# A change to a kernel

A Trainium2 kernel in Tile for eight cores. Each change is traced through the code before it is run; then its result is given, and at the end why.

## The inputs

From the reference program:

~~~python
kernel_name = 'mk_cond_seq_d2_seqx_r2_2882f8'
~~~

The reference program's inputs, by name, type and shape, before any split over the cores:

~~~text
x: bfloat16 [2, 2048, 512]
cond_1024: bfloat16 [2, 512]
L0_cond_w_scale: bfloat16 [512, 512]
L0_cond_w_offset: bfloat16 [512, 512]
L0_cond_wq: bfloat16 [512, 512]
L0_cond_wk: bfloat16 [512, 512]
L0_cond_wv: bfloat16 [512, 512]
L0_cond_wo: bfloat16 [512, 512]
L0_cond_mlp_ln_scale: bfloat16 [512]
L0_cond_w1: bfloat16 [512, 2048]
L0_cond_w2: bfloat16 [2048, 512]
L1_cond_attention_weights: bfloat16 [512, 16]
L1_cond_temperature: bfloat16 [1, 1, 16]
L1_cond_values: bfloat16 [512, 16, 64]
L1_cond_operator: bfloat16 [1024, 512]
L1_cond_ff1: bfloat16 [1024, 512]
L1_cond_ff1_bias: bfloat16 [1, 1, 512]
L1_cond_ff2: bfloat16 [512, 512]
L1_cond_ff2_bias: bfloat16 [1, 1, 512]
L1_cond_ln_gamma: bfloat16 [512]
L1_cond_ln_beta: bfloat16 [512]
~~~

## The kernel

This version passes the check below. Parts that the changes do not touch are left out, as marked.

~~~python
import numpy as np
import concourse.bass as bass
from concourse import mybir
dt = mybir.dt
F32, F16, BF16, I32 = dt.float32, dt.float16, dt.bfloat16, dt.int32
AF = mybir.ActivationFunctionType
ALU = mybir.AluOpType
AX = mybir.AxisListType
PSUM = bass.MemoryType.PSUM
GROUPS = [list(range(8))]
DELTA = 70.0
QSCALE = float(1.0 / np.sqrt(512.0))
GELU_C = float(np.sqrt(2.0 / np.pi))
def input_shard_spec():
    b = ("core_a",)
    h = ("core_b", "hbm")
    return {
        "x": (b, None, None),
        "cond_1024": (b, None),
        "L0_cond_wq": (None, h),
        "L0_cond_wk": (None, h),
        "L0_cond_wv": (None, h),
        "L1_cond_operator": (("core_a", "core_b", "hbm"), None),
    }
def _tables():
    f16 = np.float16
    inv = 10000.0 ** (-np.arange(0, 32, 2, dtype=np.float64) / 32)
    pos = (np.arange(4)[:, None, None] * 128 + np.arange(4)[None, :, None] * 512
           + np.arange(128)[None, None, :]).reshape(-1)
    grid = inv[:, None] * pos[None, :].astype(np.float64)
    cos = np.tile(np.repeat(np.cos(grid), 2, axis=0), (4, 1))
    sin = np.tile(np.repeat(np.sin(grid), 2, axis=0), (4, 1))
    cs = np.stack([cos, sin], axis=1).astype(f16)
    ident = np.eye(128, dtype=f16)
# ... lines 35 to 44 left out
    for h in range(16):
        sel[h, 64 * h:64 * h + 64] = 1.0
    percore = np.zeros((8, 128, 512 + 16), np.float32)
    for r in range(8):
        percore[r, :, :512] = (r % 4) * 512 + 1 + np.arange(512)
        for s in range(8):
            same = s // 4 == r // 4
            percore[r, :, 512 + s] = 1.0 if same and s < r else 0.0
            percore[r, :, 520 + s] = 0.0 if same else -3.0e38
    return cs, c16, sel, percore
class Window:
    def __init__(self, start, end, steps):
        self.start, self.end, self.steps, self.pos = start, end, steps, 0
    def emit(self, hs):
        n = len(self.steps)
        if hs >= self.end:
            due = n
        elif hs < self.start:
            due = 0
        else:
            due = min(n, int(np.ceil(n * (hs + 1 - self.start) / (self.end - self.start))))
        while self.pos < due:
            self.pos += 1
            self.steps[self.pos - 1]()
def kernel(tc, ins, outs):
    nc = tc.nc
    out = outs[0]
    V, S, G, T, SY = nc.vector, nc.scalar, nc.gpsimd, nc.tensor, nc.sync
    cs_t, c16, sel, percore = _tables()
    cs_d, c16_d = nc.inline_tensor(cs_t, "cs_t"), nc.inline_tensor(c16, "c16_t")
    sel_d, pc_d = nc.inline_tensor(sel, "sel_t"), nc.inline_tensor(percore, "pc_t")
    with (
        tc.sbuf_pool(name="w", bufs=1) as wp,
        tc.sbuf_pool(name="act", bufs=1) as ap,
        tc.sbuf_pool(name="tmp", bufs=2) as tp,
        tc.sbuf_pool(name="pt", bufs=3) as ptp,
        tc.tile_pool(name="ps_s", bufs=2, space=PSUM) as pss,
        tc.tile_pool(name="ps_y", bufs=1, space=PSUM) as psy,
        tc.tile_pool(name="ps_m", bufs=2, space=PSUM) as psm,
    ):
        def mps(dtype=F32):
            return psm.tile([128, 512], dtype, tag="m", name="m_ps")
        xr = ins["x"][0].rearrange("(r c p) d -> c p r d", r=4, c=4, p=128)
        xall = ap.tile([128, 4, 4, 512], BF16, name="xall", tag="xt")
        xt = [xall[:, tb] for tb in range(4)]
        for tb in range(4):
            SY.dma_start(out=xt[tb], in_=xr[tb])
        condT = wp.tile([128, 4], BF16, name="condT")
        S.dma_start(out=condT[:], in_=ins["cond_1024"][0].rearrange("(t p) -> p t", p=128))
        wso = wp.tile([128, 8, 512], BF16, name="wso", tag="wso")
        S.dma_start(out=wso[:, 0:4, :], in_=ins["L0_cond_w_scale"].rearrange("(t p) n -> p t n", p=128))
        S.dma_start(out=wso[:, 4:8, :], in_=ins["L0_cond_w_offset"].rearrange("(t p) n -> p t n", p=128))
        wqkv = wp.tile([128, 4, 384], BF16, name="wqkv", tag="wqkv")
        for i, n in enumerate(("k", "q", "v")):
            S.dma_start(out=wqkv[:, :, 128 * i:128 * i + 128],
                        in_=ins["L0_cond_w" + n].rearrange("(t p) n -> p t n", p=128))
        c16s = wp.tile([128, 1024], F16, name="c16s")
        G.dma_start(out=c16s[:], in_=c16_d[:])
        ident, rot, tri = c16s[:, 0:128], c16s[:, 128:256], c16s[:, 256:512]
        ind = c16s[0:4, 512:1024]
        css = wp.tile([128, 2, 2048], F16, name="css", tag="cs")
        for tb in range(4):
            G.dma_start(out=css[:, :, 512 * tb:512 * tb + 512], in_=cs_d[:, :, 512 * tb:512 * tb + 512])
        def loadw(ap_, shape, name, tag=None):
            t = wp.tile(shape, BF16, name=name, **({"tag": tag} if tag else {}))
            SY.dma_start(out=t[:], in_=ap_.rearrange("(t p) n -> p t n", p=128))
            return t
        def small_loads():
            d = {}
            pid = SY.partition_id()
            d["xo"] = ap.tile([128, 4, 512], BF16, name="xo")
            SY.dma_start(out=d["xo"][:], in_=ins["x"][0, bass.ds((pid % 4) * 512, 512), :]
                         .rearrange("(t p) d -> p t d", p=128))
            d["wo"] = loadw(ins["L0_cond_wo"], [128, 4, 512], "wo")
            d["w1"] = loadw(ins["L0_cond_w1"], [128, 4, 2048], "w1", "w1")
            d["w2"] = loadw(ins["L0_cond_w2"], [128, 16, 512], "w2", "w2")
            d["aw"] = loadw(ins["L1_cond_attention_weights"], [128, 4, 16], "aw")
            d["val"] = loadw(ins["L1_cond_values"].rearrange("d h k -> d (h k)"), [128, 4, 1024], "val", "cs")
            d["ff1"] = loadw(ins["L1_cond_ff1"], [128, 8, 512], "ff1", "wso")
            d["ff2"] = loadw(ins["L1_cond_ff2"], [128, 4, 512], "ff2")
            d["pcs"] = wp.tile([128, 528], F32, name="pcs")
            SY.dma_start(out=d["pcs"][:], in_=pc_d[bass.ds(pid, 1)].rearrange("a p f -> (a p) f"))
            d["sels"] = wp.tile([16, 1024], F16, name="sels")
            SY.dma_start(out=d["sels"][:], in_=sel_d[:])
            def colvec(ap1, n, name):
                t = wp.tile([128, n], BF16, name=name)
                SY.dma_start(out=t[:], in_=ap1.rearrange("(t p) -> p t", p=128))
                f = wp.tile([128, n], F32, name=name + "f")
                G.tensor_copy(out=f[:], in_=t[:])
                return f
            d["lnsc"] = colvec(ins["L0_cond_mlp_ln_scale"], 4, "lnsc")
            d["f1b"] = colvec(ins["L1_cond_ff1_bias"][0, 0], 4, "f1b")
            tmpb = wp.tile([16, 1], BF16, name="tmpb")
            SY.dma_start(out=tmpb[:], in_=ins["L1_cond_temperature"][0, 0].rearrange("(p o) -> p o", o=1))
            d["tempf"] = wp.tile([16, 1], F32, name="tempf")
            G.tensor_copy(out=d["tempf"][:], in_=tmpb[:])
            rows = wp.tile([128, 3, 512], BF16, name="rows", tag="wqkv")
            def rowvec(ap1, i):
                SY.dma_start(out=rows[:, i, :], in_=ap1.rearrange("(o n) -> o n", o=1).broadcast_to([128, 512]))
                return rows[:, i, :]
            d["f2b"] = rowvec(ins["L1_cond_ff2_bias"][0, 0], 0)
            d["gam"] = rowvec(ins["L1_cond_ln_gamma"], 1)
            d["bet"] = rowvec(ins["L1_cond_ln_beta"], 2)
            d["opT"] = wp.tile([128, 4, 128], BF16, name="opT")
            SY.dma_start_transpose(out=d["opT"][:], in_=ins["L1_cond_operator"][:, :])
            return d
        ones = wp.tile([128, 32], BF16, name="ones")
        V.memset(ones[:], 1.0)
        eps6 = wp.tile([128, 1], F32, name="eps6")
        V.memset(eps6[:], 1e-6)
        kp = ap.tile([128, 2, 2048], F16, name="kp", tag="kp")
        for hh in range(2):
            G.memset(kp[64 * hh + 32:64 * hh + 33, :, :], 1.0)
        qp = [ap.tile([128, 2, 512], F16, name=f"qp{j}", tag=f"qp{j}") for j in range(4)]
        ysend = [ap.tile([128, 8, 128], F16, name=f"ysend{j}") for j in range(2)] * 2
        yrecv = [ap.tile([128, 8, 128], F16, name=f"yrecv{j}") for j in range(4)]
        k16 = ap.tile([128, 2048], F16, name="k16")
        q16 = ap.tile([128, 2048], F16, name="q16")
        v16 = ap.tile([128, 16, 128], BF16, name="v16")
        def rsqrt_newton(dst, var, n, eps, its=2):
            v = tp.tile([128, n], F32, name="nw_v")
            i = tp.tile([128, n], I32, name="nw_i")
            a = tp.tile([128, n], F32, name="nw_a")
            V.tensor_scalar(v[:], var, eps, None, op0=ALU.add)
            V.tensor_single_scalar(i[:], v[:].bitcast(I32), 1, op=ALU.logical_shift_right)
            V.tensor_scalar(dst.bitcast(I32), i[:], -1, 1597463007, op0=ALU.mult, op1=ALU.add)
            for _ in range(its):
                V.tensor_tensor(out=a[:], in0=dst, in1=dst, op=ALU.mult)
                V.tensor_tensor(out=a[:], in0=a[:], in1=v[:], op=ALU.mult)
                V.tensor_scalar(a[:], a[:], -0.5, 1.5, op0=ALU.mult, op1=ALU.add)
                V.tensor_tensor(out=dst, in0=dst, in1=a[:], op=ALU.mult)
        xn, xnT = {}, {}
        def ln_dve_stats(tb):
            st = tp.tile([128, 4, 6], F32, name="st")
            mv = tp.tile([128, 4, 2], F32, name="mv")
            rstd = tp.tile([128, 4], F32, name="rstd")
            def stat(t):
                V.bn_stats(out=st[:, t, :], in_=xt[tb][:, t, :])
                V.bn_aggr(out=mv[:, t, :], in_=st[:, t, :])
            def fin():
                rsqrt_newton(rstd[:], mv[:, :, 1], 4, 1e-5)
                xn[tb] = tp.tile([128, 4, 512], F16, name="xn", tag="g4")
            def apply(t):
                V.tensor_scalar(xn[tb][:, t, :], xt[tb][:, t, :], mv[:, t, 0:1], rstd[:, t:t + 1],
                                op0=ALU.subtract, op1=ALU.mult)
            return ([lambda t=t: stat(t) for t in range(4)] + [fin]
                    + [lambda t=t: apply(t) for t in range(4)])
        def ln_act_stats(tb):
            sx = tp.tile([128, 4], F32, name="sx")
            sxx = tp.tile([128, 4], F32, name="sxx")
            mean = tp.tile([128, 4], F32, name="mean")
            m2 = tp.tile([128, 4], F32, name="m2")
            var = tp.tile([128, 4], F32, name="var")
            rstd = tp.tile([128, 4], F32, name="rstd")
            nmr = tp.tile([128, 4], F32, name="nmr")
            for t in range(4):
                junk = tp.tile([128, 512], BF16, name="junk", tag="h2")
                S.activation(junk[:], xt[tb][:, t, :], AF.Copy, accum_out=sx[:, t:t + 1])
                S.activation(junk[:], xt[tb][:, t, :], AF.Square, accum_out=sxx[:, t:t + 1])
            V.tensor_scalar(mean[:], sx[:], 1.0 / 512, None, op0=ALU.mult)
            V.tensor_tensor(out=m2[:], in0=mean[:], in1=mean[:], op=ALU.mult)
            V.scalar_tensor_tensor(out=var[:], in0=sxx[:], scalar=1.0 / 512, in1=m2[:], op0=ALU.mult, op1=ALU.subtract)
            rsqrt_newton(rstd[:], var[:], 4, 1e-5)
            V.scalar_tensor_tensor(out=nmr[:], in0=mean[:], scalar=-1.0, in1=rstd[:], op0=ALU.mult, op1=ALU.mult)
            xn[tb] = tp.tile([128, 4, 512], F16, name="xn", tag="g4")
            for t in range(4):
                S.activation(xn[tb][:, t, :], xt[tb][:, t, :], AF.Identity, scale=rstd[:, t:t + 1], bias=nmr[:, t:t + 1])
        def xbar(tb):
            xnT[tb] = tp.tile([128, 4, 512], F16, name="xnT")
            for t in range(4):
                SY.dma_start_transpose(out=xnT[tb][:, :, 128 * t:128 * t + 128], in_=xn[tb][:, t, :])
        for f in ln_dve_stats(0):
            f()
        xnT[0] = tp.tile([128, 4, 512], F16, name="xnT")
        for d in range(4):
            tps = mps(F16)
            for t in range(4):
                T.transpose(tps[:, 128 * t:128 * t + 128], xn[0][:, t, 128 * d:128 * d + 128], ident)
            if d % 2:
                V.tensor_copy(out=xnT[0][:, d, :], in_=tps[:])
            else:
                S.copy(xnT[0][:, d, :], tps[:])
        so_ps = mps()
        for i in range(2):
            for m in range(4):
                for k in range(4):
                    T.matmul(so_ps[:, 4 * i + m:4 * i + m + 1], lhsT=wso[:, 4 * i + k, 128 * m:128 * m + 128],
                             rhs=condT[:, k:k + 1], start=(k == 0), stop=(k == 3))
        so = wp.tile([128, 8], F32, name="so")
        V.tensor_copy(out=so[:], in_=so_ps[:, 0:8])
        off16 = wp.tile([128, 4, 1], F16, name="off16")
        V.tensor_copy(out=off16[:, :, 0], in_=so_ps[:, 4:8])
        w16 = wp.tile([128, 4, 384], F16, name="w16")
# ... lines 238 to 244 left out
        for k in range(4):
            T.matmul(ob_ps[:, 0:128], lhsT=off16[:, k, :].broadcast_to([128, 128]), rhs=wqkv[:, k, 256:384],
                     start=(k == 0), stop=(k == 3))
        ob = wp.tile([128, 2], F32, name="ob")
        V.tensor_copy(out=ob[:, 0:1], in_=ob_ps[:, 128:129])
        V.tensor_scalar(ob[:, 1:2], ob_ps[:, 129:130], QSCALE, None, op0=ALU.mult)
        obv = wp.tile([128, 128], F32, name="obv")
        V.tensor_copy(out=obv[:], in_=ob_ps[:, 0:128])
        def qkv(tb, early=False):
            blk = slice(512 * tb, 512 * tb + 512)
            raw = {}
            st = []
            def proj(i):
                ps = mps()
                for k in range(4):
                    T.matmul(ps[:], lhsT=w16[:, k, 128 * i:128 * i + 128], rhs=xnT[tb][:, k, :],
                             start=(k == 0), stop=(k == 3))
                raw[i] = tp.tile([128, 512], F16, name="raw", tag="u0")
                if early:
                    S.activation(raw[i][:], ps[:], AF.Identity, scale=QSCALE if i else 1.0, bias=ob[:, i:i + 1])
                else:
                    V.tensor_scalar(raw[i][:], ps[:], QSCALE if i else 1.0, ob[:, i:i + 1], op0=ALU.mult, op1=ALU.add)
            def rope(i):
                ps = mps()
                T.matmul(ps[:], lhsT=rot, rhs=raw[i][:], start=True, stop=True)
                t1 = tp.tile([128, 512], F16, name="t1", tag="u1")
                t2 = tp.tile([128, 512], F16, name="t2", tag="u2")
                (V if early else G).tensor_tensor(out=t1[:], in0=raw[i][:], in1=css[:, 0, blk], op=ALU.mult)
                V.tensor_tensor(out=t2[:], in0=ps[:], in1=css[:, 1, blk], op=ALU.mult)
                dst = q16 if i else k16
                V.tensor_tensor(out=dst[:, blk], in0=t1[:], in1=t2[:], op=ALU.add)
            def pad(i, h):
                hh, p = h % 2, h // 2
                if i:
                    G.tensor_copy(out=qp[tb][64 * hh:64 * hh + 32, p, :], in_=q16[32 * h:32 * h + 32, blk])
                else:
                    G.tensor_copy(out=kp[64 * hh:64 * hh + 32, p, blk], in_=k16[32 * h:32 * h + 32, blk])
            vps = {}
            def vproj(t0):
                if t0 == 0:
                    vps[0] = mps()
                for t in (t0, t0 + 1):
                    for k in range(4):
                        T.matmul(vps[0][:, 128 * t:128 * t + 128], lhsT=xnT[tb][:, k, 128 * t:128 * t + 128],
                                 rhs=w16[:, k, 256:384], start=(k == 0), stop=(k == 3))
            def vout():
                V.tensor_tensor(out=v16[:, 4 * tb:4 * tb + 4, :], in0=vps[0][:].rearrange("p (a b) -> p a b", a=4),
                                in1=obv[:].rearrange("p (o b) -> p o b", o=1).broadcast_to([128, 4, 128]), op=ALU.add)
            st = [lambda: proj(0), lambda: proj(1), lambda: rope(0), lambda: rope(1)]
            st += [lambda h=h: pad(0, h) for h in range(4)]
            st += [lambda: vproj(0), lambda: vproj(2), vout]
            st += [lambda h=h: pad(1, h) for h in range(4)]
            return st
        def rowmax(j):
            mx = tp.tile([128, 4, 4], F32, name="mx")
            cn = tp.tile([128, 4, 4], F16, name="cn")
            def one(r, h):
                ps = mps()
                hs = slice(32 * h, 32 * h + 32)
                T.matmul(ps[:], lhsT=q16[hs, 512 * j + 128 * r:512 * j + 128 * r + 128], rhs=k16[hs, 0:512],
                         start=True, stop=True)
                V.reduce_max(mx[:, r, h:h + 1], ps[:], axis=AX.X)
            def fin():
                V.tensor_scalar(cn[:], mx[:], -1.0, -DELTA, op0=ALU.mult, op1=ALU.add)
                ps = mps()
                for r in range(4):
                    T.matmul(ps[0:4, 128 * r:128 * r + 128], lhsT=cn[:, r, :], rhs=ident, start=True, stop=True)
                crow = tp.tile([4, 512], F16, name="crow", tag="h2T")
                V.tensor_copy(out=crow[:], in_=ps[0:4, :])
                for h in range(4):
                    hh, p = h % 2, h // 2
                    SY.dma_start(out=qp[j][64 * hh + 32:64 * hh + 33, p, :], in_=crow[h:h + 1, :])
            return [lambda r=r, h=h: one(r, h) for r in range(4) for h in range(4)] + [fin]
        for f in qkv(0, early=True):
            f()
        ln_act_stats(1)
        xbar(1)
        for f in rowmax(0):
            f()
        pts, ysum = {}, {}
        def scores(j, kt, p):
            if p == 0:
                pts[j, kt] = ptp.tile([128, 4, 512], BF16, name="pt")
            ps = pss.tile([128, 1024], F32, tag="s", name="s_ps")
            for hh in range(2):
                T.matmul(ps[:, 512 * hh:512 * hh + 512], lhsT=kp[64 * hh:64 * hh + 33, p, 128 * kt:128 * kt + 128],
                         rhs=qp[j][64 * hh:64 * hh + 33, p, :], start=True, stop=True)
            S.activation(pts[j, kt][:, 2 * p:2 * p + 2, :].rearrange("p a b -> p (a b)"), ps[:], AF.Exp)
        def pv(j, kt, which):
            if kt == 0 and which == 0:
                ysum[j] = (psy.tile([128, 512], F32, name="y_ps"), psy.tile([128, 512], F32, name="z_ps"))
            acc = ysum[j][which]
            for h in range(4):
                T.matmul(acc[32 * h:32 * h + 32, :], lhsT=(ones[:] if which else v16[:, kt, 32 * h:32 * h + 32]),
                         rhs=pts[j, kt][:, h, :], start=(kt == 0), stop=(kt == 15), tile_position=(0, 32 * h))
        gb = (V.partition_id() // 4) * 4
        st_ = {}
        def send(j):
            y_ps, z_ps = ysum[j]
            rs = tp.tile([128, 512], F32, name="rs", tag="rs")
            V.reciprocal(out=rs[:], in_=z_ps[:])
            V.tensor_tensor(out=ysend[j][:, bass.ds(gb, 4), :], in0=y_ps[:].rearrange("p (a b) -> p a b", a=4),
                            in1=rs[:].rearrange("p (a b) -> p a b", a=4), op=ALU.mult)
            inc = cc.remote_dma_broadcast_einops(yrecv[j][:], ysend[j][:], remote_sem=cc.sems[j],
                                                 rearrange="R p S f -> S p R f")
            cc.wait_inc(cc.sems[j], inc, acquire=[yrecv[j][:]])
        x2 = ap.tile([128, 4, 512], F32, name="x2", tag="x2")
        x2b = ap.tile([128, 4, 512], BF16, name="x2b")
        x2T = ap.tile([128, 4, 512], BF16, name="x2T")
        att = ap.tile([16, 512], F32, name="att")
        def mlp(j, last):
            L = {}
            def s_wo():
                yT = tp.tile([128, 4, 128], F16, name="yT", tag="yT")
                V.tensor_copy(out=yT[:], in_=yrecv[j][:, bass.ds(gb, 4), :])
                ps = mps()
                for g in range(4):
                    T.matmul(ps[:], lhsT=yT[:, g, :], rhs=D["wo"][:, g, :], start=(g == 0), stop=(g == 3))
                L["x1"] = tp.tile([128, 512], F32, name="x1", tag="x1")
                V.tensor_tensor(out=L["x1"][:], in0=ps[:], in1=D["xo"][:, j, :], op=ALU.add)
            def s_ln():
                x1 = L["x1"]
                st2 = tp.tile([128, 6], F32, name="st2")
                mv2 = tp.tile([128, 2], F32, name="mv2")
                V.bn_stats(out=st2[:], in_=x1[:])
                V.bn_aggr(out=mv2[:], in_=st2[:])
                rstd2 = tp.tile([128, 1], F32, name="rstd2")
                rsqrt_newton(rstd2[:], mv2[:, 1:2], 1, 1e-5)
                L["h2"] = tp.tile([128, 512], F16, name="h2", tag="h2")
                V.tensor_scalar(L["h2"][:], x1[:], mv2[:, 0:1], rstd2[:], op0=ALU.subtract, op1=ALU.mult)
            def s_tr():
                tps = mps(F16)
                for d in range(4):
                    T.transpose(tps[:, 128 * d:128 * d + 128], L["h2"][:, 128 * d:128 * d + 128], ident)
                L["h2T"] = tp.tile([128, 4, 128], F16, name="h2T", tag="h2T")
                for d in range(4):
                    V.tensor_scalar(L["h2T"][:, d, :], tps[:, 128 * d:128 * d + 128], D["lnsc"][:, d:d + 1], None,
                                    op0=ALU.mult)
                L["gT"] = tp.tile([128, 16, 128], BF16, name="gT", tag="g4")
            def s_w1(f4, half):
                if half == 0:
                    L["u"] = mps()
                ps = L["u"]
                for f in (2 * half, 2 * half + 1):
                    for d in range(4):
                        T.matmul(ps[:, 128 * f:128 * f + 128],
                                 lhsT=D["w1"][:, d, 128 * (4 * f4 + f):128 * (4 * f4 + f) + 128],
                                 rhs=L["h2T"][:, d, :], start=(d == 0), stop=(d == 3))
                if half == 0:
                    return
                dst = L["gT"][:, 4 * f4:4 * f4 + 4, :].rearrange("p a b -> p (a b)")
                if last:
                    S.activation(dst, ps[:], AF.Gelu_apprx_tanh)
                    return
                ub = tp.tile([128, 512], F16, name="ub", tag="u0")
                sq = tp.tile([128, 512], F16, name="sq", tag="u1")
                th = tp.tile([128, 512], F16, name="th", tag="u2")
                V.tensor_copy(out=ub[:], in_=ps[:])
                V.tensor_tensor(out=sq[:], in0=ub[:], in1=ub[:], op=ALU.mult)
                V.tensor_scalar(sq[:], sq[:], 0.044715, 1.0, op0=ALU.mult, op1=ALU.add)
                V.tensor_tensor(out=sq[:], in0=sq[:], in1=ub[:], op=ALU.mult)
                S.activation(th[:], sq[:], AF.Tanh, scale=GELU_C)
                V.tensor_scalar(th[:], th[:], 1.0, None, op0=ALU.add)
                V.tensor_tensor(out=dst, in0=th[:], in1=ub[:], op=ALU.mult)
            def s_w2(f4):
                if f4 == 0:
                    L["o"] = mps()
                for f in range(4 * f4, 4 * f4 + 4):
                    T.matmul(L["o"][:], lhsT=L["gT"][:, f, :], rhs=D["w2"][:, f, :], start=(f == 0), stop=(f == 15))
            def s_x2():
                V.scalar_tensor_tensor(out=x2[:, j, :], in0=L["o"][:], scalar=1.0 if last else 0.5, in1=L["x1"][:],
                                       op0=ALU.mult, op1=ALU.add)
                (S.copy if last else G.tensor_copy)(x2b[:, j, :], x2[:, j, :])
            def s_x2t():
                tps = mps(BF16)
                for d in range(4):
                    T.transpose(tps[:, 128 * d:128 * d + 128], x2b[:, j, 128 * d:128 * d + 128], identb[:])
                V.tensor_copy(out=x2T[:, :, 128 * j:128 * j + 128], in_=tps[:].rearrange("p (a b) -> p a b", a=4))
            def s_cum():
                ps = mps()
                for d in range(4):
                    o = ps[:, 128 * d:128 * d + 128]
                    for i in range(j + 1):
                        T.matmul(o, lhsT=x2b[:, i, 128 * d:128 * d + 128],
                                 rhs=tri[:, 0:128] if i == j else tri[:, 128:256], start=(i == 0), stop=(i == j))
                L["cx"] = tp.tile([128, 4, 128], BF16, name="cx", tag="yT")
                cxf = L["cx"][:].rearrange("p a b -> p (a b)")
                (S.copy if last else V.tensor_copy)(cxf, ps[:])
            def s_val(m0):
                ps = mps()
                for m in range(4):
                    for d in range(4):
                        T.matmul(ps[:, 128 * m:128 * m + 128],
                                 lhsT=D["val"][:, d, 128 * (m0 + m):128 * (m0 + m) + 128],
                                 rhs=L["cx"][:, d, :], start=(d == 0), stop=(d == 3))
                dst = cum[m0 // 4][:, :, 128 * j:128 * j + 128]
                src = ps[:].rearrange("p (a b) -> p a b", a=4)
                if last and m0:
                    S.copy(dst, src)
                else:
                    V.tensor_copy(out=dst, in_=src)
            def s_att():
                ps = mps()
                for d in range(4):
                    T.matmul(ps[0:16, 0:128], lhsT=D["aw"][:, d, :], rhs=x2T[:, d, 128 * j:128 * j + 128],
                             start=(d == 0), stop=(d == 3))
                V.tensor_copy(out=att[:, 128 * j:128 * j + 128], in_=ps[0:16, 0:128])
            steps = [s_wo, s_ln, s_tr]
            for f4 in range(4):
                steps += [lambda f4=f4: s_w1(f4, 0), lambda f4=f4: s_w1(f4, 1)]
                if last and f4:
                    steps.append(lambda f4=f4: s_w2(f4 - 1))
            steps += [lambda: s_w2(3)] if last else [lambda f4=f4: s_w2(f4) for f4 in range(4)]
            steps += [s_x2, s_cum, s_x2t, lambda: s_val(0), lambda: s_val(4), s_att]
            return steps
        identb = wp.tile([128, 128], BF16, name="identb")
        G.tensor_copy(out=identb[:], in_=ident)
        cumt = ap.tile([128, 8, 512], F32, name="cumt", tag="xt")
        cum = [cumt[:, 0:4], cumt[:, 4:8]]
# ... lines 464 to 466 left out
        stats = ap.tile([128, 8, 16], F32, name="stats")
        wof = ap.tile([128, 8, 512], BF16, name="wof")
        wofm = tp.tile([128, 512], BF16, name="wofm", tag="u0")
        f1c = wp.tile([128, 4], F16, name="f1c")
        f1cT = wp.tile([4, 128], F16, name="f1cT")
        def fuse_w(part):
            ps = mps()
            if part == 0:
                for k in range(4):
                    T.matmul(ps[:], lhsT=D["opT"][:, k, :], rhs=D["ff1"][:, 4 + k, :], start=(k == 0), stop=(k == 3))
                V.tensor_copy(out=wofm[:], in_=ps[:])
            else:
                for m in range(4):
                    for k in range(4):
                        T.matmul(ps[:, m:m + 1], lhsT=D["ff1"][:, 4 + k, 128 * m:128 * m + 128],
                                 rhs=condT[:, k:k + 1], start=(k == 0), stop=(k == 3))
                V.tensor_tensor(out=f1c[:], in0=ps[:, 0:4], in1=D["f1b"][:], op=ALU.add)
                T.matmul(ps[0:4, 128:256], lhsT=f1c[:], rhs=ident, start=True, stop=True)
                V.tensor_copy(out=f1cT[:], in_=ps[0:4, 128:256])
        windows = [
            Window(0, 3, ln_dve_stats(2) + [lambda: xbar(2)]),
            Window(0, 6, qkv(1)),
            Window(4, 11, ln_dve_stats(3) + [lambda: xbar(3)]),
            Window(7, 14, qkv(2)),
            Window(15, 22, qkv(3)),
            Window(16, 28, rowmax(1)),
        ]
        for hs in range(128):
            j, kt, p = hs // 32, (hs % 32) // 2, hs % 2
            if hs == 14:
                D.update(small_loads())
            if hs == 24:
                coll = tc.collective(replica_groups=GROUPS, sems=6,
                                     shared_outs=[y[:] for y in yrecv] + [stats[:], wof[:]])
# ... lines 501 to 503 left out
                cc.wait_inc(cc.sems[5], inc, acquire=[wof[:]])
                fuse_w(1)
            scores(j, kt, p)
            if hs >= 2:
                n = (hs - 2 - p) // 2 if p == 0 else (hs - 3) // 2
                pv(n // 16, n % 16, p)
            if hs >= 32 and hs % 32 == 2:
                send(j - 1)
                windows.append(Window(hs + 8, 32 * (j + 1) + 2, mlp(j - 1, False)))
                if j < 3:
                    windows.append(Window(hs, hs + 12, rowmax(j + 1)))
            for w in windows:
                w.emit(hs)
        for which in range(2):
            pv(3, 15, which)
        send(3)
        for w in windows:
            w.emit(10 ** 6)
        for f in mlp(3, True):
            f()
        stat = ap.tile([128, 16], F32, name="stat")
        V.memset(stat[:], -3.0e38)
        for i in range(2):
            V.tensor_copy(out=stat[:, 4 * i:4 * i + 4], in_=cum[i][:, :, 511])
        V.reduce_max(stat[0:16, 8:9], att[:], axis=AX.X)
        inc = cc.remote_dma_broadcast_einops(stats[:], stat[:], remote_sem=cc.sems[4], repeat="R p f -> S p R f")
        cc.wait_inc(cc.sems[4], inc, acquire=[stats[:]])
        coll.__exit__(None, None, None)
        fps = [pss.tile([128, 1024], F32, tag="s", name="f_ps") for _ in range(2)]
        for t in range(4):
# ... lines 534 to 539 left out
        x2f = ap.tile([128, 4, 512], F32, name="x2f", tag="kp")
        G.tensor_tensor(out=x2f[:], in0=x2[:],
                        in1=D["f2b"].rearrange("p (o f) -> p o f", o=1).broadcast_to([128, 4, 512]), op=ALU.add)
        pcs = D["pcs"]
        pm = ap.tile([128, 8, 8], F32, name="pm")
        V.tensor_tensor(out=pm[:], in0=stats[:, :, 0:8].rearrange("p r d -> p d r"),
                        in1=pcs[:, 512:520].rearrange("p (o r) -> p o r", o=1).broadcast_to([128, 8, 8]), op=ALU.mult)
        pref = ap.tile([128, 8], F32, name="pref")
        V.reduce_sum(pref[:], pm[:], axis=AX.X)
        gm8 = ap.tile([16, 8], F32, name="gm8")
        V.tensor_tensor(out=gm8[:], in0=stats[0:16, :, 8], in1=pcs[0:16, 520:528], op=ALU.add)
        gm = ap.tile([16, 1], F32, name="gm")
        V.reduce_max(gm[:], gm8[:], axis=AX.X)
        nb = ap.tile([16, 1], F32, name="nb")
        V.scalar_tensor_tensor(out=nb[:], in0=gm[:], scalar=-1.0, in1=D["tempf"][:], op0=ALU.mult, op1=ALU.mult)
        e = ap.tile([16, 512], F32, name="e", tag="qp0")
        S.activation(e[:], att[:], AF.Exp, scale=D["tempf"][:], bias=nb[:])
        den = ap.tile([16, 512], F32, name="den", tag="qp1")
        rat = ap.tile([16, 512], BF16, name="rat", tag="qp2")
        def ratio(c):
            V.tensor_tensor(out=den[:, c], in0=e[:, c], in1=pcs[0:16, c], op=ALU.mult)
            V.tensor_scalar(den[:, c], den[:, c], 1e-30, None, op0=ALU.add)
            V.reciprocal(out=den[:, c], in_=den[:, c])
            V.tensor_tensor(out=rat[:, c], in0=e[:, c], in1=den[:, c], op=ALU.mult)
        ov = out.rearrange("b (r t p) d -> p (b r) t d", r=4, t=4, p=128)
        fall2 = [wp.tile([128, 2, 8, 512], BF16, name=f"fall{i}", tag=f"w{i + 1}") for i in range(2)]
        falls = [fall2[t // 2][:, t % 2] for t in range(4)]
        with tc.collective(replica_groups=GROUPS, sems=4, shared_outs=[f[:] for f in fall2]) as c2:
            for t in range(4):
# ... lines 569 to 573 left out
                ao = tp.tile([128, 8, 128], BF16, name="ao", tag="x1")
# ... lines 575 to 583 left out
                rT = tp.tile([128, 4, 128], BF16, name="rT", tag="u0")
# ... lines 585 to 589 left out
                ps = psy.tile([128, 512], F32, name="o_ps", tag=("y_ps" if t % 2 else "z_ps"))
                for k in range(4):
                    T.matmul(ps[:], lhsT=rT[:, k, :], rhs=D["ff2"][:, k, :], start=(k == 0), stop=(k == 3))
                res = tp.tile([128, 512], F32, name="res", tag="rs")
                V.tensor_tensor(out=res[:], in0=ps[:], in1=x2f[:, t, :], op=ALU.add)
                st3 = tp.tile([128, 6], F32, name="st3")
                mv3 = tp.tile([128, 2], F32, name="mv3")
                V.bn_stats(out=st3[:], in_=res[:])
                V.bn_aggr(out=mv3[:], in_=st3[:])
                rstd3 = tp.tile([128, 1], F32, name="rstd3")
                S.activation(rstd3[:], mv3[:, 1:2], AF.Sqrt, bias=eps6[:])
                V.reciprocal(out=rstd3[:], in_=rstd3[:])
                V.scalar_tensor_tensor(out=res[:], in0=res[:], scalar=mv3[:, 0:1], in1=D["gam"],
                                       op0=ALU.subtract, op1=ALU.mult)
                fin = tp.tile([128, 512], BF16, name="fin", tag="u1")
                V.scalar_tensor_tensor(out=fin[:], in0=res[:], scalar=rstd3[:], in1=D["bet"], op0=ALU.mult, op1=ALU.add)
                inc = c2.remote_dma_broadcast_einops(falls[t], fin[:], remote_sem=c2.sems[t], repeat="R p f -> S p R f")
                c2.wait_inc(c2.sems[t], inc, acquire=[falls[t]])
                SY.dma_start(out=ov[:, 0:4, t, :], in_=falls[t][:, 0:4, :])
                S.dma_start(out=ov[:, 4:8, t, :], in_=falls[t][:, 4:8, :])
~~~

## The check

Each version is built for the chip and then run in the instruction-level simulator with its race detector on. The run must end, and the outputs must be finite and agree with the reference within bounds. A version can fail by a data race, a semaphore race, a deadlock, NaN or inf, wrong values, a read of memory that it has not written, or a refusal by the build. The simulator fills memory that was never written with NaN and refuses most reads of bytes that still belong to an earlier tile. Tile gives a tile its slot at its first write; tiles of one tag take their slots in the order in which the code first writes them, while other ready work may be reordered; a deadlock over slots is found when the kernel is built. The race detector takes semaphore waits and drains, with what follows from them, as order. Queue order serves between TensorE's matmuls and transposes, except in the row-tile case below; on another engine it does not order a compute instruction's write after an earlier compute instruction's read, whatever the distance. It also counts as data races, when nothing orders them, two engines on one PSUM bank and 32-partition quadrant, reads included; two matmuls from different row tiles of one tiling mode into one bank and quadrant; and two Pool instructions in which different Q7 cores both read or both write the same 16 partitions, the cores being counted from each operand's start partition. A wait on an engine's compute instruction covers its earlier compute instructions. Most reads of SBUF or PSUM bytes last written under another tensor's name are refused, padding included.

## Change 1, to the kernel above

~~~diff
--- before.py
+++ after.py
@@ -8,6 +8,7 @@
 AX = mybir.AxisListType
 PSUM = bass.MemoryType.PSUM
 GROUPS = [list(range(8))]
+ET = mybir.EngineType
 DELTA = 70.0
 QSCALE = float(1.0 / np.sqrt(512.0))
 GELU_C = float(np.sqrt(2.0 / np.pi))
@@ -52,20 +53,18 @@
             percore[r, :, 512 + s] = 1.0 if same and s < r else 0.0
             percore[r, :, 520 + s] = 0.0 if same else -3.0e38
     return cs, c16, sel, percore
-class Window:
-    def __init__(self, start, end, steps):
-        self.start, self.end, self.steps, self.pos = start, end, steps, 0
-    def emit(self, hs):
-        n = len(self.steps)
-        if hs >= self.end:
-            due = n
-        elif hs < self.start:
-            due = 0
-        else:
-            due = min(n, int(np.ceil(n * (hs + 1 - self.start) / (self.end - self.start))))
-        while self.pos < due:
-            self.pos += 1
-            self.steps[self.pos - 1]()
+class Timeline:
+    def __init__(self):
+        self.at = {}
+    def add(self, base, steps):
+        for off, f in steps:
+            self.at.setdefault(base + off, []).append(f)
+    def run(self, hs):
+        for f in self.at.pop(hs, []):
+            f()
+    def rest(self):
+        for hs in sorted(self.at):
+            self.run(hs)
 def kernel(tc, ins, outs):
     nc = tc.nc
     out = outs[0]
@@ -84,27 +83,31 @@
     ):
         def mps(dtype=F32):
             return psm.tile([128, 512], dtype, tag="m", name="m_ps")
+        order = tc.manual_schedule(engines={ET.PE, ET.Activation, ET.DVE, ET.SP})
+        order.__enter__()
         xr = ins["x"][0].rearrange("(r c p) d -> c p r d", r=4, c=4, p=128)
         xall = ap.tile([128, 4, 4, 512], BF16, name="xall", tag="xt")
         xt = [xall[:, tb] for tb in range(4)]
-        for tb in range(4):
-            SY.dma_start(out=xt[tb], in_=xr[tb])
+        SY.dma_start(out=xt[0], in_=xr[0])
+        wqkv = wp.tile([128, 4, 384], BF16, name="wqkv", tag="wqkv")
         condT = wp.tile([128, 4], BF16, name="condT")
+        wso = wp.tile([128, 8, 512], BF16, name="wso", tag="wso")
+        c16s = wp.tile([128, 1024], F16, name="c16s")
+        css = wp.tile([128, 2, 2048], F16, name="css", tag="cs")
         S.dma_start(out=condT[:], in_=ins["cond_1024"][0].rearrange("(t p) -> p t", p=128))
-        wso = wp.tile([128, 8, 512], BF16, name="wso", tag="wso")
-        S.dma_start(out=wso[:, 0:4, :], in_=ins["L0_cond_w_scale"].rearrange("(t p) n -> p t n", p=128))
-        S.dma_start(out=wso[:, 4:8, :], in_=ins["L0_cond_w_offset"].rearrange("(t p) n -> p t n", p=128))
-        wqkv = wp.tile([128, 4, 384], BF16, name="wqkv", tag="wqkv")
+        S.dma_start(out=c16s[:], in_=c16_d[:])
+        SY.dma_start(out=wso[:, 0:4, :], in_=ins["L0_cond_w_scale"].rearrange("(t p) n -> p t n", p=128))
         for i, n in enumerate(("k", "q", "v")):
             S.dma_start(out=wqkv[:, :, 128 * i:128 * i + 128],
                         in_=ins["L0_cond_w" + n].rearrange("(t p) n -> p t n", p=128))
-        c16s = wp.tile([128, 1024], F16, name="c16s")
-        G.dma_start(out=c16s[:], in_=c16_d[:])
+        SY.dma_start(out=wso[:, 4:8, :], in_=ins["L0_cond_w_offset"].rearrange("(t p) n -> p t n", p=128))
+        SY.dma_start(out=css[:, :, 0:512], in_=cs_d[:, :, 0:512])
+        for tb in range(1, 4):
+            SY.dma_start(out=xt[tb], in_=xr[tb])
+        for tb in range(1, 4):
+            SY.dma_start(out=css[:, :, 512 * tb:512 * tb + 512], in_=cs_d[:, :, 512 * tb:512 * tb + 512])
         ident, rot, tri = c16s[:, 0:128], c16s[:, 128:256], c16s[:, 256:512]
         ind = c16s[0:4, 512:1024]
-        css = wp.tile([128, 2, 2048], F16, name="css", tag="cs")
-        for tb in range(4):
-            G.dma_start(out=css[:, :, 512 * tb:512 * tb + 512], in_=cs_d[:, :, 512 * tb:512 * tb + 512])
         def loadw(ap_, shape, name, tag=None):
             t = wp.tile(shape, BF16, name=name, **({"tag": tag} if tag else {}))
             SY.dma_start(out=t[:], in_=ap_.rearrange("(t p) n -> p t n", p=128))
@@ -156,10 +159,11 @@
         for hh in range(2):
             G.memset(kp[64 * hh + 32:64 * hh + 33, :, :], 1.0)
         qp = [ap.tile([128, 2, 512], F16, name=f"qp{j}", tag=f"qp{j}") for j in range(4)]
+        for j in range(4):
+            for hh in range(2):
+                G.memset(qp[j][64 * hh + 32:64 * hh + 33, :, :], 0.0)
         ysend = [ap.tile([128, 8, 128], F16, name=f"ysend{j}") for j in range(2)] * 2
         yrecv = [ap.tile([128, 8, 128], F16, name=f"yrecv{j}") for j in range(4)]
-        k16 = ap.tile([128, 2048], F16, name="k16")
-        q16 = ap.tile([128, 2048], F16, name="q16")
         v16 = ap.tile([128, 16, 128], BF16, name="v16")
         def rsqrt_newton(dst, var, n, eps, its=2):
             v = tp.tile([128, n], F32, name="nw_v")
@@ -189,7 +193,7 @@
                                 op0=ALU.subtract, op1=ALU.mult)
             return ([lambda t=t: stat(t) for t in range(4)] + [fin]
                     + [lambda t=t: apply(t) for t in range(4)])
-        def ln_act_stats(tb):
+        def ln_act(tb):
             sx = tp.tile([128, 4], F32, name="sx")
             sxx = tp.tile([128, 4], F32, name="sxx")
             mean = tp.tile([128, 4], F32, name="mean")
@@ -197,33 +201,32 @@
             var = tp.tile([128, 4], F32, name="var")
             rstd = tp.tile([128, 4], F32, name="rstd")
             nmr = tp.tile([128, 4], F32, name="nmr")
-            for t in range(4):
+            def stat(t):
                 junk = tp.tile([128, 512], BF16, name="junk", tag="h2")
                 S.activation(junk[:], xt[tb][:, t, :], AF.Copy, accum_out=sx[:, t:t + 1])
                 S.activation(junk[:], xt[tb][:, t, :], AF.Square, accum_out=sxx[:, t:t + 1])
-            V.tensor_scalar(mean[:], sx[:], 1.0 / 512, None, op0=ALU.mult)
-            V.tensor_tensor(out=m2[:], in0=mean[:], in1=mean[:], op=ALU.mult)
-            V.scalar_tensor_tensor(out=var[:], in0=sxx[:], scalar=1.0 / 512, in1=m2[:], op0=ALU.mult, op1=ALU.subtract)
-            rsqrt_newton(rstd[:], var[:], 4, 1e-5)
-            V.scalar_tensor_tensor(out=nmr[:], in0=mean[:], scalar=-1.0, in1=rstd[:], op0=ALU.mult, op1=ALU.mult)
-            xn[tb] = tp.tile([128, 4, 512], F16, name="xn", tag="g4")
-            for t in range(4):
-                S.activation(xn[tb][:, t, :], xt[tb][:, t, :], AF.Identity, scale=rstd[:, t:t + 1], bias=nmr[:, t:t + 1])
+            def fin():
+                V.tensor_scalar(mean[:], sx[:], 1.0 / 512, None, op0=ALU.mult)
+                V.tensor_tensor(out=m2[:], in0=mean[:], in1=mean[:], op=ALU.mult)
+                V.scalar_tensor_tensor(out=var[:], in0=sxx[:], scalar=1.0 / 512, in1=m2[:],
+                                       op0=ALU.mult, op1=ALU.subtract)
+                rsqrt_newton(rstd[:], var[:], 4, 1e-5)
+                V.scalar_tensor_tensor(out=nmr[:], in0=mean[:], scalar=-1.0, in1=rstd[:], op0=ALU.mult, op1=ALU.mult)
+                xn[tb] = tp.tile([128, 4, 512], F16, name="xn", tag="g4")
+            def apply(t):
+                S.activation(xn[tb][:, t, :], xt[tb][:, t, :], AF.Identity, scale=rstd[:, t:t + 1],
+                             bias=nmr[:, t:t + 1])
+            return stat, fin, apply
         def xbar(tb):
             xnT[tb] = tp.tile([128, 4, 512], F16, name="xnT")
             for t in range(4):
                 SY.dma_start_transpose(out=xnT[tb][:, :, 128 * t:128 * t + 128], in_=xn[tb][:, t, :])
-        for f in ln_dve_stats(0):
+        l0 = ln_dve_stats(0)
+        for f in l0:
             f()
-        xnT[0] = tp.tile([128, 4, 512], F16, name="xnT")
-        for d in range(4):
-            tps = mps(F16)
-            for t in range(4):
-                T.transpose(tps[:, 128 * t:128 * t + 128], xn[0][:, t, 128 * d:128 * d + 128], ident)
-            if d % 2:
-                V.tensor_copy(out=xnT[0][:, d, :], in_=tps[:])
-            else:
-                S.copy(xnT[0][:, d, :], tps[:])
+        stat1, fin1, apply1 = ln_act(1)
+        stat1(0)
+        stat1(1)
         so_ps = mps()
         for i in range(2):
             for m in range(4):
@@ -250,6 +253,17 @@
         V.tensor_scalar(ob[:, 1:2], ob_ps[:, 129:130], QSCALE, None, op0=ALU.mult)
         obv = wp.tile([128, 128], F32, name="obv")
         V.tensor_copy(out=obv[:], in_=ob_ps[:, 0:128])
+        xnT[0] = tp.tile([128, 4, 512], F16, name="xnT")
+        for d in range(4):
+            tps = mps(F16)
+            for t in range(4):
+                T.transpose(tps[:, 128 * t:128 * t + 128], xn[0][:, t, 128 * d:128 * d + 128], ident)
+            if d % 2:
+                V.tensor_copy(out=xnT[0][:, d, :], in_=tps[:])
+            else:
+                S.copy(xnT[0][:, d, :], tps[:])
+        stat1(2)
+        stat1(3)
         def qkv(tb, early=False):
             blk = slice(512 * tb, 512 * tb + 512)
             raw = {}
@@ -271,14 +285,14 @@
                 t2 = tp.tile([128, 512], F16, name="t2", tag="u2")
                 (V if early else G).tensor_tensor(out=t1[:], in0=raw[i][:], in1=css[:, 0, blk], op=ALU.mult)
                 V.tensor_tensor(out=t2[:], in0=ps[:], in1=css[:, 1, blk], op=ALU.mult)
-                dst = q16 if i else k16
-                V.tensor_tensor(out=dst[:, blk], in0=t1[:], in1=t2[:], op=ALU.add)
+                raw[i] = tp.tile([128, 512], F16, name="kq", tag="kq")
+                V.tensor_tensor(out=raw[i][:], in0=t1[:], in1=t2[:], op=ALU.add)
             def pad(i, h):
                 hh, p = h % 2, h // 2
                 if i:
-                    G.tensor_copy(out=qp[tb][64 * hh:64 * hh + 32, p, :], in_=q16[32 * h:32 * h + 32, blk])
+                    G.tensor_copy(out=qp[tb][64 * hh:64 * hh + 32, p, :], in_=raw[i][32 * h:32 * h + 32, :])
                 else:
-                    G.tensor_copy(out=kp[64 * hh:64 * hh + 32, p, blk], in_=k16[32 * h:32 * h + 32, blk])
+                    G.tensor_copy(out=kp[64 * hh:64 * hh + 32, p, blk], in_=raw[i][32 * h:32 * h + 32, :])
             vps = {}
             def vproj(t0):
                 if t0 == 0:
@@ -290,19 +304,19 @@
             def vout():
                 V.tensor_tensor(out=v16[:, 4 * tb:4 * tb + 4, :], in0=vps[0][:].rearrange("p (a b) -> p a b", a=4),
                                 in1=obv[:].rearrange("p (o b) -> p o b", o=1).broadcast_to([128, 4, 128]), op=ALU.add)
-            st = [lambda: proj(0), lambda: proj(1), lambda: rope(0), lambda: rope(1)]
-            st += [lambda h=h: pad(0, h) for h in range(4)]
-            st += [lambda: vproj(0), lambda: vproj(2), vout]
-            st += [lambda h=h: pad(1, h) for h in range(4)]
-            return st
+            def pads(i):
+                for h in range(4):
+                    pad(i, h)
+            return [(0, lambda: proj(0)), (1, lambda: proj(1)), (2, lambda: rope(0)), (3, lambda: rope(1)),
+                    (3, lambda: pads(0)), (4, lambda: vproj(0)), (5, lambda: vproj(2)), (5, vout), (5, lambda: pads(1))]
         def rowmax(j):
             mx = tp.tile([128, 4, 4], F32, name="mx")
             cn = tp.tile([128, 4, 4], F16, name="cn")
             def one(r, h):
                 ps = mps()
-                hs = slice(32 * h, 32 * h + 32)
-                T.matmul(ps[:], lhsT=q16[hs, 512 * j + 128 * r:512 * j + 128 * r + 128], rhs=k16[hs, 0:512],
-                         start=True, stop=True)
+                hh, p = h % 2, h // 2
+                T.matmul(ps[:], lhsT=qp[j][64 * hh:64 * hh + 33, p, 128 * r:128 * r + 128],
+                         rhs=kp[64 * hh:64 * hh + 33, p, 0:512], start=True, stop=True)
                 V.reduce_max(mx[:, r, h:h + 1], ps[:], axis=AX.X)
             def fin():
                 V.tensor_scalar(cn[:], mx[:], -1.0, -DELTA, op0=ALU.mult, op1=ALU.add)
@@ -314,10 +328,12 @@
                 for h in range(4):
                     hh, p = h % 2, h // 2
                     SY.dma_start(out=qp[j][64 * hh + 32:64 * hh + 33, p, :], in_=crow[h:h + 1, :])
-            return [lambda r=r, h=h: one(r, h) for r in range(4) for h in range(4)] + [fin]
-        for f in qkv(0, early=True):
+            return [lambda r=r, h=h: one(r, h) for h in range(4) for r in range(4)] + [fin]
+        for _, f in qkv(0, early=True):
             f()
-        ln_act_stats(1)
+        fin1()
+        for t in range(4):
+            apply1(t)
         xbar(1)
         for f in rowmax(0):
             f()
@@ -396,16 +412,19 @@
                 if last:
                     S.activation(dst, ps[:], AF.Gelu_apprx_tanh)
                     return
-                ub = tp.tile([128, 512], F16, name="ub", tag="u0")
-                sq = tp.tile([128, 512], F16, name="sq", tag="u1")
-                th = tp.tile([128, 512], F16, name="th", tag="u2")
+                L["ub", f4] = ub = tp.tile([128, 512], F16, name="ub", tag=f"u{f4 % 3}")
+                L["sq", f4] = sq = tp.tile([128, 512], F16, name="sq", tag=f"v{f4 % 2}")
                 V.tensor_copy(out=ub[:], in_=ps[:])
                 V.tensor_tensor(out=sq[:], in0=ub[:], in1=ub[:], op=ALU.mult)
                 V.tensor_scalar(sq[:], sq[:], 0.044715, 1.0, op0=ALU.mult, op1=ALU.add)
                 V.tensor_tensor(out=sq[:], in0=sq[:], in1=ub[:], op=ALU.mult)
-                S.activation(th[:], sq[:], AF.Tanh, scale=GELU_C)
+            def s_tanh(f4):
+                S.activation(L["sq", f4][:], L["sq", f4][:], AF.Tanh, scale=GELU_C)
+            def s_gelu(f4):
+                th = L["sq", f4]
                 V.tensor_scalar(th[:], th[:], 1.0, None, op0=ALU.add)
-                V.tensor_tensor(out=dst, in0=th[:], in1=ub[:], op=ALU.mult)
+                V.tensor_tensor(out=L["gT"][:, 4 * f4:4 * f4 + 4, :].rearrange("p a b -> p (a b)"), in0=th[:],
+                                in1=L["ub", f4][:], op=ALU.mult)
             def s_w2(f4):
                 if f4 == 0:
                     L["o"] = mps()
@@ -449,14 +468,19 @@
                     T.matmul(ps[0:16, 0:128], lhsT=D["aw"][:, d, :], rhs=x2T[:, d, 128 * j:128 * j + 128],
                              start=(d == 0), stop=(d == 3))
                 V.tensor_copy(out=att[:, 128 * j:128 * j + 128], in_=ps[0:16, 0:128])
-            steps = [s_wo, s_ln, s_tr]
+            def s_w1f(f4):
+                s_w1(f4, 0)
+                s_w1(f4, 1)
+            tail = [s_x2, s_cum, s_x2t, lambda: s_val(0), lambda: s_val(4), s_att]
+            if last:
+                steps = [s_wo, s_ln, s_tr] + [lambda f4=f4: s_w1f(f4) for f4 in range(4)]
+                steps += [lambda f4=f4: s_w2(f4) for f4 in range(4)] + tail
+                return list(enumerate(steps))
+            steps = [(0, s_wo), (1, s_ln), (5, s_tr)]
             for f4 in range(4):
-                steps += [lambda f4=f4: s_w1(f4, 0), lambda f4=f4: s_w1(f4, 1)]
-                if last and f4:
-                    steps.append(lambda f4=f4: s_w2(f4 - 1))
-            steps += [lambda: s_w2(3)] if last else [lambda f4=f4: s_w2(f4) for f4 in range(4)]
-            steps += [s_x2, s_cum, s_x2t, lambda: s_val(0), lambda: s_val(4), s_att]
-            return steps
+                steps += [(7 + f4, lambda f4=f4: s_w1f(f4)), (10 + f4, lambda f4=f4: s_tanh(f4)),
+                          (11 + f4, lambda f4=f4: s_gelu(f4)), (13 + f4, lambda f4=f4: s_w2(f4))]
+            return steps + list(zip((17, 19, 20, 21, 22, 23), tail))
         identb = wp.tile([128, 128], BF16, name="identb")
         G.tensor_copy(out=identb[:], in_=ident)
         cumt = ap.tile([128, 8, 512], F32, name="cumt", tag="xt")
@@ -483,17 +507,17 @@
                 V.tensor_tensor(out=f1c[:], in0=ps[:, 0:4], in1=D["f1b"][:], op=ALU.add)
                 T.matmul(ps[0:4, 128:256], lhsT=f1c[:], rhs=ident, start=True, stop=True)
                 V.tensor_copy(out=f1cT[:], in_=ps[0:4, 128:256])
-        windows = [
-            Window(0, 3, ln_dve_stats(2) + [lambda: xbar(2)]),
-            Window(0, 6, qkv(1)),
-            Window(4, 11, ln_dve_stats(3) + [lambda: xbar(3)]),
-            Window(7, 14, qkv(2)),
-            Window(15, 22, qkv(3)),
-            Window(16, 28, rowmax(1)),
-        ]
+        line = Timeline()
+        line.add(0, qkv(1))
+        l2, l3 = ln_dve_stats(2), ln_dve_stats(3)
+        line.add(0, [(i // 2, f) for i, f in enumerate(l2)] + [(4, lambda: xbar(2))])
+        line.add(5, [(i // 2, f) for i, f in enumerate(l3)] + [(4, lambda: xbar(3))])
+        line.add(8, qkv(2))
+        line.add(15, qkv(3))
+        line.add(10, [(i, f) for i, f in enumerate(rowmax(1))])
         for hs in range(128):
             j, kt, p = hs // 32, (hs % 32) // 2, hs % 2
-            if hs == 14:
+            if hs == 12:
                 D.update(small_loads())
             if hs == 24:
                 coll = tc.collective(replica_groups=GROUPS, sems=6,
@@ -504,22 +528,21 @@
                 cc.wait_inc(cc.sems[5], inc, acquire=[wof[:]])
                 fuse_w(1)
             scores(j, kt, p)
-            if hs >= 2:
-                n = (hs - 2 - p) // 2 if p == 0 else (hs - 3) // 2
-                pv(n // 16, n % 16, p)
+            if hs >= 2 and p == 0:
+                n = hs // 2 - 1
+                pv(n // 16, n % 16, 0)
+                pv(n // 16, n % 16, 1)
             if hs >= 32 and hs % 32 == 2:
                 send(j - 1)
-                windows.append(Window(hs + 8, 32 * (j + 1) + 2, mlp(j - 1, False)))
+                line.add(hs + 8, mlp(j - 1, False))
                 if j < 3:
-                    windows.append(Window(hs, hs + 12, rowmax(j + 1)))
-            for w in windows:
-                w.emit(hs)
+                    line.add(hs, [(i // 2, f) for i, f in enumerate(rowmax(j + 1))])
+            line.run(hs)
         for which in range(2):
             pv(3, 15, which)
         send(3)
-        for w in windows:
-            w.emit(10 ** 6)
-        for f in mlp(3, True):
+        line.rest()
+        for _, f in mlp(3, True):
             f()
         stat = ap.tile([128, 16], F32, name="stat")
         V.memset(stat[:], -3.0e38)
@@ -607,3 +630,4 @@
                 c2.wait_inc(c2.sems[t], inc, acquire=[falls[t]])
                 SY.dma_start(out=ov[:, 0:4, t, :], in_=falls[t][:, 0:4, :])
                 S.dma_start(out=ov[:, 4:8, t, :], in_=falls[t][:, 4:8, :])
+        order.__exit__(None, None, None)
~~~

### Trace

1. Hunks in order.
   - `ET` is added, and `Window` becomes `Timeline`.
   - `tc.manual_schedule` over PE, Activation, DVE and SP is entered before the loads. The loads are reordered and c16s/css move off Pool.
   - qp rows 32 and 96 are zeroed; k16/q16 are removed.
   - `ln_act` is split into stat, fin and apply. Block 0's transposes move after `ob`.
   - rope writes a new tile, tag `kq`. `rowmax` reads qp/kp with K=33.
   - The GELU is split into s_w1f, s_tanh and s_gelu, with tags `u{f4%3}` and `v{f4%2}`.
   - The loop gets new offsets, `small_loads` at hs 12, and both pv halves on even hs. `order.__exit__` closes the kernel.

2. Who writes the rows that `rowmax` now reads? The matmul reads `qp[j][64 * hh:64 * hh + 33, p, ...]` and `kp[64 * hh:64 * hh + 33, p, 0:512]`. Rows 0–31 of each half come from `pad`. The 33rd is row 32 or 96: kp has `memset(..., 1.0)`, qp has the new `memset(..., 0.0)`. The extra product is 0·1 = 0, so the maximum is unchanged. `fin` later overwrites the qp row by DMA, and Tile tracks that write after the matmul reads. No NaN enters here.

3. Is each block padded before its readers are emitted?
   - qkv(1), base 0: pads(0) at hs 3, vout and pads(1) at 5. kp block 1 is first read at hs 8, v16 block 1 by pv n=4 at hs 10.
   - qkv(2), base 8: pads(0) at 11, vout at 13. Reads are at 16 and 18.
   - qkv(3), base 15: pads(0) at 18, vout and pads(1) at 20. Reads are at 24 and 26.
   - rowmax(1) starts at hs 10, after qp[1] at 5; its fin is at 26, before scores j=1 at 32. rowmax(2) starts at 34 and rowmax(3) at 66.
   Every read follows its writer.

4. Normalised inputs. l2 has nine items at `i // 2`: fin at 2, the last apply at 4, and xbar(2) is appended after it at 4; qkv(2) starts at 8. l3 has fin at 7, the last apply and then xbar(3) at 9; qkv(3) starts at 15. xnT has two slots: xnT[2] takes xnT[0]'s, and xnT[3] at hs 9 takes xnT[1]'s, last read by vproj(2) at hs 5. xn (tag g4) takes slots 0, 1, 0, 1, each released by transposes already emitted. These close.

5. `kq` has two buffers. rope(0) and rope(1) fill both; pads(0) and pads(1) free them by offset 5, and the next qkv's rope(0) comes at 8+2. Pads remain on Pool, start at 32h, and are the tile's only Pool readers. The t1 multiply reads the separate `raw` tile in `u0`.

6. In-order engines bring a deadlock question: does any first write need a release lying behind it on its own queue? At hs 12 SP issues `val` (tag `cs`, one buffer), which must wait for css. css is last read by rope at hs 17 and 18, on Pool and DVE. Those need xnT[3], whose transposes are on SP at hs 9, ahead of `val`. PE, Activation and DVE need nothing from `small_loads` up to hs 18. The Pool copies in `colvec` do need later SP loads, but Pool is absent from the engine set, so ready t1 and pad work may go ahead. The next SP work, rowmax(1)'s crow at 26, comes after. No cycle.

7. PSUM y and z have one buffer each. At hs 34, n = 16, so `pv(1,0,0)` and `pv(1,0,1)` are emitted before `send(0)`. PE stops at the first write until DVE reads the old y_ps and z_ps. DVE's earlier work depends only on PE work through hs 33, and pv(0,15) was issued at hs 32. DVE reaches `send(0)` and frees both. The same holds at 66 and 98. pv(3,15) runs before send(3).

8. Tag `m` has two slots. vps spans offsets 4–5, and one rowmax tile turns over beside it at hs 12. `L["o"]` spans 13–17, after w1f finishes at 10, and rowmax ends at mlp offset 0. One slot remains free throughout. so_ps is read by the off16 copy before the transposes; lines 238–244 are left out, so their PSUM use is not traced.

9. Bank conflicts: could rowmax's two row tiles (start 0 and 64) meet in one bank? Each `one` has its own m_ps tile, and a slot is reused only after its `reduce_max`. The Trainium skill on PSUM warns that different row tiles in one bank and quadrant collide; separate banks and the release wait keep these apart.

10. GELU order for one f4: w1f at 7+f4, tanh at 10+f4, gelu at 11+f4, w2 at 13+f4. At f4=3: 10, 13, 14, 16; s_x2 at 17. ub's u0 holds f4 0 and 3 in two slots, u1 and u2 one each; v0 holds sq 0 and 2, v1 holds 1 and 3. Tanh in place, plus one, times ub, with scale 0.5 at s_x2, is the former arithmetic. The last mlp returns through `AF.Gelu_apprx_tanh` before needing sq.

11. Tail: mlp(2) starts at 106, so s_val(4) at 128 and s_att at 129 fall to `line.rest()`, which runs in sorted order before mlp(3) and `stat`. Nothing is dropped. Appending at hs precedes `line.run(hs)`, so offset 0 of rowmax also runs.

12. Space: k16 and q16 free 8 KiB; kq takes 2 KiB and v0/v1 take 4 KiB. The total falls. The memsets at start partitions 32 and 96 match kp's shape on Pool, in SBUF.

13. Cross-core order: each core emits its send before the matching acquire, and each final iteration broadcasts `fin` before its SP and Activation output DMAs. In-order Activation waits there only for peers at the same t. Lines 501–503 are left out, so that send's engine is not seen.

14. Nothing fails in the printed lines. The riskiest access is `val` taking css's slot on an in-order SP at hs 12; it closes because xbar(3) is queued at hs 9 and Pool stays free to reorder. Next is the 33rd qp row, closed by its zero memset. A pass is forecast, with some doubt left for the manual order.

Verdict before the run: it passes the check (chance of passing: 80 in 100).

### Result

The version passed the check.

## Why change 1 passed

A near version produced NaN or inf:

~~~text
concourse.bass_interp.WorkerFailure: Worker process crashed during simulation: 1 (exit code 1), 2 (exit code 1), 3 (exit code 1), 4 (exit code 1), 5 (exit code 1), 6 (exit code 1), 7 (exit code 1), 8 (exit code 1)
Worker 1 raised bass_rust.NonfiniteError: dt.float32@s_ps_1086_set:[[1024, 128], [1, 1024]]_acted has 2249 nonfinite elements, 1.715850830078125%
(The other workers' errors are in this exception's `raised`, and on stderr.)
~~~

From that version to this one:

~~~diff
--- before.py
+++ after.py
@@ -515,5 +515,5 @@
         line.add(8, qkv(2))
         line.add(15, qkv(3))
-        line.add(16, [(i, f) for i, f in enumerate(rowmax(1))])
+        line.add(10, [(i, f) for i, f in enumerate(rowmax(1))])
         for hs in range(128):
             j, kt, p = hs // 32, (hs % 32) // 2, hs % 2
~~~

The deciding constraint is when the shift row reaches `qp[1]`. `rowmax(1)` has 16 `one` items and then `fin`, and `line.add(10, [(i, f) ...])` gives one item per hs, so `fin` runs at 10 + 16 = 26. Its DMAs replace the zeros of `G.memset(qp[j][64 * hh + 32:64 * hh + 33, :, :], 0.0)` six steps before `scores(1, 0, 0)` at hs 32 reads the row against kp's ones.

With base 16, `fin` falls at 32. The loop calls `scores(j, kt, p)` before `line.run(hs)`, so that one score tile is written while the row is still zero. Tile orders accesses as the code writes them, so the DMA follows that read. `AF.Exp` then gets raw scores without minus the maximum minus `DELTA`, and large ones overflow. The message fits: a [128, 1024] `s_ps` result after activation, with 2249 of 131072 elements (1.7159%) nonfinite. It does not name the step; hs 32, p = 0, is the only score tile that the differing line changes, as hs 33 is emitted after `fin`. The zero memset keeps `rowmax`'s own read sound but is no shift for `scores`. The deciding rule comes from the code (call order and offsets); the message shows only the nonfinite results.

On a chip. No chip run of this version is shown, and a pass in the simulator leaves that open.

The trace in hindsight. The forecast was right. Step 3 decided it: "its fin is at 26, before scores j=1 at 32", which recounts correctly. Step 14 ranks `val` first and calls the qp row "closed by its zero memset"; that closes only the read in `rowmax`. For `scores` the zero is the hazard, closed by `fin` at 26. Step 8's "beside it at hs 12" is short: `vproj(0)` opens vps before a rowmax tile at hs 12 and also at hs 19; the second slot serves both. The other counts hold, including 106 + 22 = 128 and 8 KiB freed against 6 KiB added. Steps 8 and 13 left unprinted lines untraced; the pass settles, for the simulator, the doubts there and about the manual order.

To carry over. When step offsets are rescheduled, check that the last item of each producer list falls strictly before the consumer's loop step if the consumer is emitted first in that step, and that a placeholder value safe for one reader is replaced before the next reader.
